# A change to a kernel

A Trainium2 kernel in Tile. Each change is traced through the code before it is run; then its result is given, and at the end why.

## The inputs

The reference program's inputs, by name, type and shape:

~~~text
x: float32 [4, 1024, 512]
ctx_768: float32 [4, 1024, 384]
L0_xattn_Wq: float32 [512, 1024]
L0_xattn_Wk: float32 [384, 1024]
L0_xattn_Wv: float32 [384, 1024]
L0_xattn_Wo: float32 [1024, 512]
L0_xattn_bo: float32 [512]
L0_xattn_gamma: float32 [512]
L0_xattn_beta: float32 [512]
L1_xattn_norm_w: float32 [512]
L1_xattn_wq: float32 [512, 512]
L1_xattn_wkv: float32 [384, 1024]
L1_xattn_wout: float32 [512, 512]
~~~

## The kernel

This version passes the check below.

~~~python
from contextlib import ExitStack
from itertools import chain
import numpy as np
import concourse.bass as bass
import concourse.tile as tile
from concourse import mybir
from concourse._compat import with_exitstack
from concourse.masks import make_identity
F32 = mybir.dt.float32
F32R = mybir.dt.float32r
AF = mybir.ActivationFunctionType
ALU = mybir.AluOpType
AX = mybir.AxisListType
P = 128
S = 1024
NT = S // P
DQ = 512
NQ = DQ // P
DC = 384
NC_ = DC // P
H = 16
HD0 = 64
INNER = H * HD0
NPAIR = INNER // P
HD1 = 32
NGRP = DQ // P
EPS = 1e-5
EPS_L2 = 1e-12
QB = 256
BUFS = {"stk": 5, "qst": 4, "e4": 8, "wo": 2, "os": 1, "hT": 4, "w": 2, "w3": 3, "raw": 1, "f0": 1, "f1": 2, "p4": 4, "in": 2}
R0, R1 = (0.5, 0), 1.3
SCALE1 = float(np.sqrt(np.float32(HD1)))
@with_exitstack
def xattn_kernel(ctx: ExitStack, tc: tile.TileContext, a: dict, out: bass.AP):
    nc = tc.nc
    x, c = a["x"], a["ctx_768"]
    B = x.shape[0]
    const = ctx.enter_context(tc.tile_pool(name="const", bufs=1))
    sb = ctx.enter_context(tc.tile_pool(name="sb", bufs=2))
    dram = ctx.enter_context(tc.tile_pool(name="dram", bufs=1, space=bass.MemoryType.DRAM))
    psum = ctx.enter_context(tc.tile_pool(name="psum", bufs=2, space=bass.MemoryType.PSUM))
    halves = []
    def bank(name, tag):
        if tag == "s":
            if not halves:
                two = psum.tile([P, 2, 512], F32, tag=tag, name=name)
                halves.extend((two[:, 1, :], two[:, 0, :]))
            return halves.pop()
        return psum.tile([P, 512], F32, tag=tag, bufs={"pe": 3, "acc": 1}[tag], name=name)
    def pair_(name, tag, dt=F32):
        return sb.tile([P, 2, 512], dt, tag=tag, bufs=BUFS[tag], name=name)
    def one(name, tag):
        return sb.tile([P, 512], F32, tag=tag, bufs=BUFS[tag], name=name)
    ident = const.tile([P, P], F32, name="ident")
    make_identity(nc, ident)
    ones = const.tile([P, HD0], F32, name="ones")
    nc.gpsimd.memset(ones, 1.0)
    nhalf = const.tile([P, 16], F32, name="nhalf")
    nc.gpsimd.memset(nhalf, -0.5)
    cols = const.tile([P, 3, NQ], F32, name="cols")
    for i, n in enumerate(("gamma", "beta", "norm_w")):
        nc.scalar.dma_start(cols[:, i, :], a[n])
    bo = const.tile([P, DQ], F32, name="bo")
    nc.scalar.dma_start(bo, a["bo"].partition_broadcast(P))
    cos = const.tile([P, NT, HD1], F32, name="cos")
    nc.scalar.dma_start(cos, a["cos"])
    sin = const.tile([P, NT, HD1], F32, name="sin")
    nc.scalar.dma_start(sin, a["sin"])
    def move(o, i):
        nc.sync.dma_start(o.bitcast(F32), i.bitcast(F32))
    def rsqrt(o, v):
        nc.gpsimd.tensor_tensor(o, v, nhalf[:, : v.shape[1]], ALU.pow)
    def split(hi, lo, src):
        nc.scalar.copy(hi, src)
        nc.vector.tensor_sub(lo, src, hi)
    kept = {}
    def weight(b, name, i, tag, j=0):
        key = f"{name}_{i}_{j}"
        w = pair_(f"w_{key}_{b}", tag, F32R)
        if key not in kept:
            raw = one(f"raw_{key}", "raw")
            if name in ("Wq", "Wk"):
                n = NQ if name == "Wq" else NC_
                src = a[name][:, i * P : (i + 1) * P].rearrange("(n p) m -> p n m", p=P)
                nc.sync.dma_start(raw[:, : n * P].rearrange("p (n m) -> p n m", n=n), src)
            else:
                n = 4
                nc.sync.dma_start(raw, a[name][i * P : (i + 1) * P, j * 512 : (j + 1) * 512])
            split(w[:, 0, : n * P], w[:, 1, : n * P], raw[:, : n * P])
            kept[key] = dram.tile([P, 2, n * P], F32R, name=f"d_{key}")
            move(kept[key], w[:, :, : n * P])
        else:
            move(w[:, :, : kept[key].shape[2]], kept[key])
        return w
    def product(pp, terms):
        n = len(terms)
        for i, (lh, ll, rh, rl) in enumerate(terms):
            nc.tensor.matmul(pp, lh, rh, start=i == 0, stop=False)
            nc.tensor.matmul(pp, lh, rl, start=False, stop=False)
            nc.tensor.matmul(pp, ll, rh, start=False, stop=i == n - 1)
    def by_columns(w, m, rhs, n):
        s = [slice(k * m, (k + 1) * m) for k in range(n)]
        return [(w[:, 0, s[k]], w[:, 1, s[k]], *rhs[k]) for k in range(n)]
    def rotated(b, t, pp, dst, name, tag, acc):
        hd = HD1 // 2
        def heads(ap):
            return ap.rearrange("p (h d) -> p h d", d=HD1)
        def spread(ap):
            return ap.to_broadcast([P, H, ap.shape[2]])
        c_, s_ = cos[:, t : t + 1, :], sin[:, t : t + 1, :]
        uw = pair_(f"{name}_uw", tag)
        u, w = uw[:, 0, :], uw[:, 1, :]
        nc.vector.tensor_mul(heads(u), heads(pp), spread(c_))
        nc.vector.tensor_mul(heads(w)[:, :, :hd], heads(pp)[:, :, hd:], spread(s_[:, :, :hd]))
        nc.vector.tensor_mul(heads(w)[:, :, hd:], heads(pp)[:, :, :hd], spread(s_[:, :, hd:]))
        nc.gpsimd.tensor_add(u, u, w)
        nc.scalar.activation(w, u, AF.Square)
        ss = sb.tile([P, H], F32, tag="ss", bufs=4, name=f"{name}_s")
        nc.vector.tensor_reduce(ss, heads(w), AX.X, ALU.add)
        sm = sb.tile([P, H], F32, tag="sm", bufs=4, name=f"{name}_m")
        nc.vector.tensor_scalar_max(sm, ss, EPS_L2 * EPS_L2)
        ri = sb.tile([P, H], F32, tag="ri", bufs=4, name=f"{name}_r")
        rsqrt(ri, sm)
        nc.vector.tensor_mul(heads(w), heads(u), ri.unsqueeze(2).to_broadcast([P, H, HD1]))
        def rest():
            pt = bank(f"{name}_t", acc)
            for g in range(NGRP):
                nc.tensor.transpose(pt[:, g * P : (g + 1) * P], w[:, g * P : (g + 1) * P], ident)
            hl = pair_(f"{name}_hl", tag, F32R)
            split(hl[:, 0, :], hl[:, 1, :], pt)
            for i in range(2):
                move(
                    dst[i, :, :, t * P : (t + 1) * P].rearrange("g p s -> p g s"),
                    hl[:, i, :].rearrange("p (g s) -> p g s", g=NGRP),
                )
        return rest
    def norm_T(b, h, layer, xt, tag, hTtag, acc):
        n = f"{layer}_{b}_{h}"
        rs = sb.tile([P, 4], F32, tag=f"rs{layer}", bufs=2, name=f"rs{n}")
        ve = sb.tile([P, 4], F32, tag=f"ve{layer}", bufs=2, name=f"ve{n}")
        mv = sb.tile([P, 4, 2], F32, tag=f"mv{layer}", bufs=2, name=f"mv{n}")
        if layer == 0:
            xh = xt
            for t in range(4):
                st = sb.tile([P, 6], F32, tag="st", bufs=2, name=f"st{n}_{t}")
                nc.vector.bn_stats(st, xt[t])
                nc.vector.bn_aggr(mv[:, t, :], st)
            nc.vector.tensor_scalar(ve, mv[:, :, 1], 1.0, EPS, ALU.mult, ALU.add)
            rsqrt(rs, ve)
            for t in range(4):
                nc.vector.tensor_scalar(xh[t], xt[t], mv[:, t, 0:1], rs[:, t : t + 1], ALU.subtract, ALU.mult)
        else:
            xp = [pair_(f"xh{n}_{t}", tag) for t in range(2)]
            xh = [xp[t // 2][:, t % 2, :] for t in range(4)]
            for t in range(4):
                nc.scalar.activation(xh[t], xt[t], AF.Square, accum_out=mv[:, t, 0:1])
            nc.vector.tensor_scalar(ve, mv[:, :, 0], 1.0 / DQ, EPS, ALU.mult, ALU.add)
            rsqrt(rs, ve)
            for t in range(4):
                nc.vector.tensor_scalar_mul(xh[t], xt[t], rs[:, t : t + 1])
        def rest(res):
            for k in range(NQ):
                pp = bank(f"pth{n}_{k}", acc)
                for t in range(4):
                    nc.tensor.transpose(pp[:, t * P : (t + 1) * P], xh[t][:, k * P : (k + 1) * P], ident)
                hT = pair_(f"hT{n}_{k}", hTtag, F32R)
                full = one(f"hf{n}_{k}", f"f{layer}")
                if layer == 0:
                    nc.vector.tensor_scalar(full, pp, cols[:, 0, k : k + 1], cols[:, 1, k : k + 1], ALU.mult, ALU.add)
                else:
                    nc.vector.tensor_scalar_mul(full, pp, cols[:, 2, k : k + 1])
                split(hT[:, 0, :], hT[:, 1, :], full)
                res.append((hT[:, 0, :], hT[:, 1, :]))
        return rest
    class Given:
        def __init__(g, b):
            g.layer0 = False
            g.q0 = [dram.tile([2, P, S], F32R, name=f"q0_{b}_{p}") for p in range(NPAIR)]
            g.k0 = [dram.tile([2, P, S], F32R, name=f"k0_{b}_{p}") for p in range(NPAIR)]
            g.v0 = dram.tile([P, NT, INNER], F32, name=f"v0_{b}")
            g.k1 = dram.tile([2, NGRP, P, S], F32R, name=f"k1_{b}")
            g.v1 = dram.tile([P, NT, DQ], F32, name=f"v1_{b}")
    def given(b, g):
        def keep(pp, dst, h, name):
            hl = pair_(name, "p4", F32R)
            split(hl[:, 0, :], hl[:, 1, :], pp)
            move(dst[:, :, h * 512 : (h + 1) * 512].rearrange("i p s -> p i s"), hl)
        def load(src, h, width, name):
            tiles = [pair_(f"{name}_{b}_{h}_{t}", "in") for t in range(2)]
            for t in range(2):
                r0 = (4 * h + 2 * t) * P
                nc.sync.dma_start(tiles[t][:, :, :width], src[b, r0 : r0 + 2 * P, :].rearrange("(t p) d -> p t d", p=P))
            return [tiles[t // 2][:, t % 2, :] for t in range(4)]
        ct = []
        raw = [load(c, h, DC, "c") for h in range(2)]
        yield
        for h in range(2):
            hi = sb.tile([P, NC_, 512], F32R, tag="ctx", bufs=4, name=f"ch_{b}_{h}")
            lo = sb.tile([P, NC_, 512], F32R, tag="ctx", bufs=4, name=f"cl_{b}_{h}")
            for k in range(NC_):
                pp = bank(f"ptc_{b}_{h}_{k}", "pe")
                for t in range(4):
                    nc.tensor.transpose(pp[:, t * P : (t + 1) * P], raw[h][t][:, k * P : (k + 1) * P], ident)
                split(hi[:, k, :], lo[:, k, :], pp)
            ct.append([(hi[:, k, :], lo[:, k, :]) for k in range(NC_)])
            yield
        hT = [[], []]
        def norm(h):
            later = norm_T(b, h, 0, load(x, h, DQ, "x0"), None, "hT", "pe")
            yield
            later(hT[h])
            yield
        def K():
            for p in range(NPAIR):
                w = weight(b, "Wk", p, "w")
                for h in range(2):
                    pp = bank(f"pk_{b}_{p}_{h}", "pe")
                    product(pp, by_columns(w, P, ct[h], NC_))
                    keep(pp, g.k0[p], h, f"k0_{b}_{p}_{h}")
                    yield
        def Q(h):
            for p in range(NPAIR):
                w = weight(b, "Wq", p, "w")
                pp = bank(f"pq_{b}_{p}_{h}", "pe")
                product(pp, by_columns(w, P, hT[h], NQ))
                keep(pp, g.q0[p], h, f"q0_{b}_{p}_{h}")
                yield
        def tokens(name, j, finish):
            w = [weight(b, name, k, "w3", j) for k in range(NC_)]
            for t in range(NT):
                pp = bank(f"p{name}_{b}_{j}_{t}", "pe")
                s = slice((t % 4) * P, (t % 4 + 1) * P)
                c_ = ct[t // 4]
                product(pp, [(c_[k][0][:, s], c_[k][1][:, s], w[k][:, 0, :], w[k][:, 1, :]) for k in range(NC_)])
                yield from finish(t, pp)
        def keep_v(dst, name):
            two = [None]
            def finish(t, pp):
                if t % 2 == 0:
                    two[0] = pair_(f"{name}_{t}", "p4")
                nc.any.tensor_copy(two[0][:, t % 2, :], pp)
                if t % 2 == 1:
                    nc.sync.dma_start(dst[:, t - 1 : t + 1, :], two[0])
                yield
            return finish
        def V(j):
            return tokens("Wv", j, keep_v(g.v0[:, :, j * 512 : (j + 1) * 512], f"v0_{b}_{j}"))
        def K1():
            rest = []
            def finish(t, pp):
                rest.append(rotated(b, t, pp, g.k1, f"k1_{b}_{t}", "p4", "pe"))
                yield
                if t:
                    rest[t - 1]()
            yield from tokens("wkv", 0, finish)
            yield
            rest[-1]()
        V1 = tokens("wkv", 1, keep_v(g.v1, f"v1_{b}"))
        n0, n1 = norm(0), norm(1)
        k0 = K()
        run(n0, 1)
        for i in range(16):
            if i == 6:
                run(n0, 1)
                yield
                run(n1, 1)
            run(k0, 1)
            yield
        if b == 0:
            yield from turns(Q(0), V(0))
            run(n1, 1)
            yield from turns(Q(1), V(1))
            g.layer0 = True
            yield from K1()
            yield from V1
        else:
            yield from turns(Q(0), K1())
            yield from V(0)
            run(n1, 1)
            yield from turns(Q(1), chain(V(1), V1))
            g.layer0 = True
    def stack0(src, heads, tok, order, name, tag):
        s = sb.tile([P, len(heads), tok.stop - tok.start], F32R, tag=tag, bufs=BUFS[tag], name=name)
        r = slice(heads[0] * HD0, (heads[-1] + 1) * HD0)
        for i, part in enumerate(order):
            move(s[i * HD0 : (i + 1) * HD0], src[part, r, tok].rearrange("(j d) s -> d j s", d=HD0))
        return s
    def attend0(b, g, xt):
        for t in range(NT):
            xt.append(sb.tile([P, DQ], F32, tag="x", bufs=8, name=f"x_{b}_{t}"))
            nc.sync.dma_start(xt[t], x[b, t * P : (t + 1) * P, :])
            nc.gpsimd.tensor_add(xt[t], xt[t], bo)
        for p in range(NPAIR):
            yield from pair0(b, p, g, xt)
    def pair0(b, p, g, xt):
        n = f"{b}_{p}"
        ks = [stack0(g.k0[p], (j,), slice(0, S), (0, 1), f"ks_{n}_{j}", "stk") for j in range(2)]
        v = sb.tile([P, NT, P], F32, tag="v", bufs=2, name=f"v_{n}")
        nc.sync.dma_start(v, g.v0[:, :, p * P : (p + 1) * P])
        wo = weight(b, "Wo", p, "wo")
        r = [slice(j * HD0, (j + 1) * HD0) for j in range(2)]
        for qb in range(S // QB):
            if qb % 2 == 0:
                tok = slice(qb * QB, (qb + 2) * QB)
                qs = [stack0(g.q0[p], (0, 1), tok, (o, 1 - o), f"q{o}_{n}_{qb}", "qst") for o in range(2)]
            eT = [
                [sb.tile([P, 4, QB], F32, tag="e4", bufs=BUFS["e4"], name=f"eT_{n}_{qb}_{j}_{g_}") for g_ in range(2)]
                for j in range(2)
            ]
            rT = None
            for i in range(QB // P):
                q0 = (qb % 2) * QB + i * P
                rb = sb.tile([P, P], F32, tag="rb", bufs=2, name=f"rb_{n}_{qb}_{i}")
                li = sb.tile([P, 2], F32, tag="li", bufs=4, name=f"li_{n}_{qb}_{i}")
                for j in range(2):
                    sc = psum.tile([P, S], F32, tag="s", name=f"s0_{n}_{qb}_{i}_{j}")
                    for o in range(2):
                        for kb in range(2):
                            nc.tensor.matmul(
                                sc[:, kb * 512 : (kb + 1) * 512],
                                qs[o][:, j, q0 : q0 + P],
                                ks[j][:, 0, kb * 512 : (kb + 1) * 512],
                                start=o == 0,
                                stop=o == 1,
                            )
                    m = sb.tile([P, 1], F32, tag="m", bufs=4, name=f"m_{n}_{qb}_{i}_{j}")
                    nc.vector.tensor_reduce(m, sc, AX.X, ALU.max, negate=True)
                    e = sb.tile([P, S], F32, tag="e4", bufs=BUFS["e4"], name=f"e0_{n}_{qb}_{i}_{j}")
                    l = sb.tile([P, 1], F32, tag="l", bufs=4, name=f"l_{n}_{qb}_{i}_{j}")
                    nc.scalar.activation(e, sc, AF.Exp, bias=m, accum_out=l)
                    nc.vector.reciprocal(li[:, j : j + 1], l)
                    nc.gpsimd.tensor_scalar(rb[:, r[j]], ones, li[:, j : j + 1], HD0**-0.5, ALU.mult, ALU.mult)
                    for g_ in range(2):
                        pp = bank(f"pe_{n}_{qb}_{i}_{j}_{g_}", "pe")
                        for k in range(4):
                            nc.tensor.transpose(
                                pp[:, k * P : (k + 1) * P], e[:, (4 * g_ + k) * P : (4 * g_ + k + 1) * P], ident
                            )
                        to = eT[j][g_][:, :, i * P : (i + 1) * P]
                        of = pp.rearrange("p (k q) -> p k q", q=P)
                        if g_ == 0:
                            nc.vector.tensor_copy(to, of)
                        else:
                            nc.scalar.copy(to, of)
                rT = rT if i else bank(f"rT_{n}_{qb}", "pe")
                nc.tensor.transpose(
                    rT[:, i * P : (i + 1) * P], rb, ident
                )
            vals = one(f"vals_{n}_{qb}", "f1")[:, :QB]
            nc.scalar.copy(vals, rT[:, :QB])
            av = bank(f"av_{n}_{qb}", "acc")
            for k in range(NT):
                for j in range(2):
                    nc.tensor.matmul(
                        av[r[j], :QB], v[:, k, r[j]], eT[j][k // 4][:, k % 4, :], start=k == 0, stop=k == NT - 1
                    )
            nc.vector.tensor_mul(vals, av[:, :QB], vals)
            vs = sb.tile([P, 2, QB], F32R, tag="vs", bufs=2, name=f"vs_{n}_{qb}")
            split(vs[:, 0, :], vs[:, 1, :], vals)
            add_projection(vs, wo, xt[qb * 2 : qb * 2 + 2], f"po0_{n}_{qb}")
            yield
    def add_projection(vs, w, xt, name, tag="acc", first=0):
        for i, x_ in enumerate(xt, first):
            pp = bank(f"{name}_{i}", tag)
            s = slice(i * P, (i + 1) * P)
            product(pp, [(vs[:, 0, s], vs[:, 1, s], w[:, 0, :], w[:, 1, :])])
            nc.vector.tensor_add(x_, x_, pp)
    def turns(*steps):
        steps = list(steps)
        while steps:
            for s in list(steps):
                if next(s, "end") == "end":
                    steps.remove(s)
                else:
                    yield
    def query1(b, xt, qd):
        w = [weight(b, "wq", k, "e4") for k in range(NQ)]
        rest = []
        for h in range(2):
            hT = []
            later = norm_T(b, h, 1, xt[4 * h : 4 * h + 4], "qst", "e4", "s")
            yield
            later(hT)
            yield
            for t in range(4):
                pp = bank(f"pq1_{b}_{h}_{t}", "s")
                s = slice(t * P, (t + 1) * P)
                product(pp, [(hT[k][0][:, s], hT[k][1][:, s], w[k][:, 0, :], w[k][:, 1, :]) for k in range(NQ)])
                rest.append(rotated(b, 4 * h + t, pp, qd, f"q1_{b}_{h}_{t}", "qst", "s"))
                yield
                if len(rest) > 1:
                    rest.pop(0)()
        yield
        rest.pop(0)()
    def stack1(src, g, heads, tok, is_k, name, tag):
        s = sb.tile([P, len(heads), tok.stop - tok.start], F32R, tag=tag, bufs=BUFS[tag], name=name)
        r = slice(heads[0] * HD1, (heads[-1] + 1) * HD1)
        for i in range(4):
            part = i // 2 if is_k else i % 2
            move(s[i * HD1 : (i + 1) * HD1], src[part, g, r, tok].rearrange("(j d) s -> d j s", d=HD1))
        return s
    def attend1(b, qd, kd, vd, xt):
        last = None
        for g in range(NGRP):
            n = f"{b}_{g}"
            ks = [stack1(kd, g, (j,), slice(0, S), True, f"k1s_{n}_{j}", "stk") for j in range(4)]
            v = sb.tile([P, NT, P], F32, tag="v", bufs=2, name=f"v1_{n}")
            nc.sync.dma_start(v, vd[:, :, g * P : (g + 1) * P])
            wo = weight(b, "wout", g, "wo")
            for qb in range(2):
                tok = slice(qb * 512, (qb + 1) * 512)
                qs = [stack1(qd, g, (2 * u, 2 * u + 1), tok, False, f"q1s_{n}_{qb}_{u}", "qst") for u in range(2)]
                av = bank(f"av1_{n}_{qb}", "acc")
                es = [pair_(f"es_{n}_{qb}_{u}", "e4") for u in range(2)]
                for k in range(NT):
                    for u in range(2):
                        e = es[u] if k == 0 else pair_(f"e1_{n}_{qb}_{k}_{u}", "e4")
                        sc = psum.tile([P, 2, 512], F32, tag="s", name=f"s1_{n}_{qb}_{k}_{u}")
                        for j in range(2):
                            kj = ks[2 * u + j][:, 0, k * P : (k + 1) * P]
                            nc.tensor.matmul(sc[:, j, :], kj, qs[u][:, j, :], start=True, stop=True)
                        nc.scalar.activation(e, sc, AF.Exp, scale=SCALE1)
                        for j in range(2):
                            r = slice((2 * u + j) * HD1, (2 * u + j + 1) * HD1)
                            nc.tensor.matmul(av[r, :], v[:, k, r], e[:, j, :], start=k == 0, stop=k == NT - 1)
                        if k:
                            nc.vector.tensor_add(es[u], es[u], e)
                    if last and next(last, "end") == "end":
                        last = None
                    yield
                last = finish1(n, qb, es, av, wo, xt)
        for _ in last:
            yield
        for t in range(NT):
            nc.sync.dma_start(out[b, t * P : (t + 1) * P, :], xt[t])
    def finish1(n, qb, es, av, wo, xt):
        o = one(f"o_{n}_{qb}", "f1")
        nc.scalar.copy(o, av)
        yield
        sums = bank(f"l1_{n}_{qb}", "pe")
        for j in range(4):
            nc.tensor.matmul(
                sums[j * HD1 : (j + 1) * HD1, :], ones[:, :HD1], es[j // 2][:, j % 2, :], start=True, stop=True
            )
        rc = one(f"rc_{n}_{qb}", "f1")
        nc.vector.reciprocal(rc, sums)
        nc.vector.tensor_mul(o, o, rc)
        vs = pair_(f"os_{n}_{qb}", "os", F32R)
        split(vs[:, 0, :], vs[:, 1, :], o)
        yield
        yield
        for i in range(2):
            add_projection(vs, wo, xt[qb * 4 + 2 * i : qb * 4 + 2 * i + 2], f"po1_{n}_{qb}", "pe", 2 * i)
            yield
    def run(steps, n):
        for _ in range(n):
            next(steps, None)
    def layer1(b, g, xt):
        qd = dram.tile([2, NGRP, P, S], F32R, name=f"q1_{b}")
        yield from query1(b, xt, qd)
        yield from attend1(b, qd, g.k1, g.v1, xt)
    def both(main, side, ratio):
        due = 0.0
        for _ in main:
            due += ratio
            while due >= 1:
                due -= 1
                next(side, None)
    batches = [Given(b) for b in range(B)]
    todo = [given(b, g) for b, g in enumerate(batches)]
    while not batches[0].layer0:
        next(todo[0])
    for b, g in enumerate(batches):
        xt = []
        nxt = todo[b + 1] if b + 1 < B else iter(())
        both(attend0(b, g, xt), chain(todo[b], nxt), R0[b > 0])
        for _ in todo[b]:
            pass
        both(layer1(b, g, xt), nxt, R1)
def _rope_tables():
    inv_freq = 1.0 / 10000.0 ** (np.arange(0, HD1, 2, dtype=np.float32) / HD1)
    freqs = np.einsum("i,j->ij", np.arange(S, dtype=np.float32), inv_freq)
    emb = np.concatenate([freqs, freqs], axis=-1)
    cos, sin = np.cos(emb).astype(np.float32), np.sin(emb).astype(np.float32)
    sin[:, : HD1 // 2] *= -1
    return [np.ascontiguousarray(v.reshape(NT, P, HD1).transpose(1, 0, 2)) for v in (cos, sin)]
def kernel(**inputs):
    import concourse.bacc as bacc
    from concourse.bass_utils import run_bass_kernel_spmd as run
    def by_feature(v):
        return np.ascontiguousarray(np.asarray(v).reshape(NQ, P).T)
    L0, L1 = "L0_xattn_", "L1_xattn_"
    given = {n: np.ascontiguousarray(inputs[n]) for n in ("x", "ctx_768")}
    given |= {n: np.ascontiguousarray(inputs[L0 + n]) for n in ("Wq", "Wk", "Wv", "Wo", "bo")}
    given |= {n: by_feature(inputs[L0 + n]) for n in ("gamma", "beta")}
    given |= {n: np.ascontiguousarray(inputs[L1 + n]) for n in ("wq", "wkv", "wout")}
    given["norm_w"] = by_feature(inputs[L1 + "norm_w"])
    given["cos"], given["sin"] = _rope_tables()
    nc = bacc.Bacc("TRN2", target_bir_lowering=False, num_devices=1)
    arrays = {f"in_{n}_dram": v for n, v in given.items()}
    aps = {n: nc.dram_tensor(f"in_{n}_dram", v.shape, F32, kind="ExternalInput").ap() for n, v in given.items()}
    out = nc.dram_tensor("out_0_dram", given["x"].shape, F32, kind="ExternalOutput").ap()
    with tile.TileContext(nc, schedule_with_timeline_sim=True) as tc:
        xattn_kernel(tc, aps, out)
    r = run(nc, [arrays], core_ids=[0])
    return r.results[0]["out_0_dram"]
~~~

## The check

Each version is built for the chip and then run in the instruction-level simulator with its race detector on. The run must end, and the outputs must be finite and agree with the reference within bounds. A version can fail by a data race, a semaphore race, a deadlock, NaN or inf, wrong values, a read of memory that it has not written, or a refusal by the build. The simulator fills memory that was never written with NaN and refuses most reads of bytes that still belong to an earlier tile. Tile gives a tile its slot at its first write; tiles of one tag take their slots in the order in which the code first writes them, while other ready work may be reordered; a deadlock over slots is found when the kernel is built.

## Change 1, to the kernel above

~~~diff
--- before.py
+++ after.py
@@ -1,4 +1,5 @@
 from contextlib import ExitStack
+from functools import partial
 from itertools import chain
 import numpy as np
 import concourse.bass as bass
@@ -27,8 +28,8 @@
 EPS = 1e-5
 EPS_L2 = 1e-12
 QB = 256
-BUFS = {"stk": 5, "qst": 4, "e4": 8, "wo": 2, "os": 1, "hT": 4, "w": 2, "w3": 3, "raw": 1, "f0": 1, "f1": 2, "p4": 4, "in": 2}
-R0, R1 = (0.5, 0), 1.3
+BUFS = {"stk": 5, "qst": 4, "e4": 8, "wo": 2, "os": 1, "hT": 4, "w": 5, "raw": 1, "f0": 1, "f1": 2, "p4": 4, "in": 2}
+R0, R1, NFIRST, QA, QR, TQ, QR1, QS = 0.16, 1.2, 1, 4, 1, "qst", 1.3, 8
 SCALE1 = float(np.sqrt(np.float32(HD1)))
 @with_exitstack
 def xattn_kernel(ctx: ExitStack, tc: tile.TileContext, a: dict, out: bass.AP):
@@ -92,6 +93,9 @@
         else:
             move(w[:, :, : kept[key].shape[2]], kept[key])
         return w
+    def together(first, last):
+        why = mybir.DependencyInfo(mybir.DependencyClass.Sync, mybir.DependencyReason.DATA)
+        tc.add_manual_dep(first.ins, last.ins.name, why, reason="column tiles side by side")
     def product(pp, terms):
         n = len(terms)
         for i, (lh, ll, rh, rl) in enumerate(terms):
@@ -101,7 +105,7 @@
     def by_columns(w, m, rhs, n):
         s = [slice(k * m, (k + 1) * m) for k in range(n)]
         return [(w[:, 0, s[k]], w[:, 1, s[k]], *rhs[k]) for k in range(n)]
-    def rotated(b, t, pp, dst, name, tag, acc):
+    def rotated(b, t, pp, dst, at, name, tag, acc):
         hd = HD1 // 2
         def heads(ap):
             return ap.rearrange("p (h d) -> p h d", d=HD1)
@@ -130,7 +134,7 @@
             split(hl[:, 0, :], hl[:, 1, :], pt)
             for i in range(2):
                 move(
-                    dst[i, :, :, t * P : (t + 1) * P].rearrange("g p s -> p g s"),
+                    dst[i, :, :, at * P : (at + 1) * P].rearrange("g p s -> p g s"),
                     hl[:, i, :].rearrange("p (g s) -> p g s", g=NGRP),
                 )
         return rest
@@ -226,7 +230,7 @@
                 keep(pp, g.q0[p], h, f"q0_{b}_{p}_{h}")
                 yield
         def tokens(name, j, finish):
-            w = [weight(b, name, k, "w3", j) for k in range(NC_)]
+            w = [weight(b, name, k, "w", j) for k in range(NC_)]
             for t in range(NT):
                 pp = bank(f"p{name}_{b}_{j}_{t}", "pe")
                 s = slice((t % 4) * P, (t % 4 + 1) * P)
@@ -248,7 +252,7 @@
         def K1():
             rest = []
             def finish(t, pp):
-                rest.append(rotated(b, t, pp, g.k1, f"k1_{b}_{t}", "p4", "pe"))
+                rest.append(rotated(b, t, pp, g.k1, t, f"k1_{b}_{t}", "p4", "pe"))
                 yield
                 if t:
                     rest[t - 1]()
@@ -266,7 +270,7 @@
                 run(n1, 1)
             run(k0, 1)
             yield
-        if b == 0:
+        if b < NFIRST:
             yield from turns(Q(0), V(0))
             run(n1, 1)
             yield from turns(Q(1), V(1))
@@ -290,16 +294,23 @@
             xt.append(sb.tile([P, DQ], F32, tag="x", bufs=8, name=f"x_{b}_{t}"))
             nc.sync.dma_start(xt[t], x[b, t * P : (t + 1) * P, :])
             nc.gpsimd.tensor_add(xt[t], xt[t], bo)
+        left = Left()
         for p in range(NPAIR):
-            yield from pair0(b, p, g, xt)
-    def pair0(b, p, g, xt):
+            yield from pair0(b, p, g, xt, left)
+        left.tile()
+        for _ in chain(left.block, left.next):
+            yield
+    class Left:
+        tile = staticmethod(lambda: None)
+        block = next = iter(())
+    def pair0(b, p, g, xt, left):
         n = f"{b}_{p}"
         ks = [stack0(g.k0[p], (j,), slice(0, S), (0, 1), f"ks_{n}_{j}", "stk") for j in range(2)]
         v = sb.tile([P, NT, P], F32, tag="v", bufs=2, name=f"v_{n}")
         nc.sync.dma_start(v, g.v0[:, :, p * P : (p + 1) * P])
         wo = weight(b, "Wo", p, "wo")
-        r = [slice(j * HD0, (j + 1) * HD0) for j in range(2)]
         for qb in range(S // QB):
+            after = left.next
             if qb % 2 == 0:
                 tok = slice(qb * QB, (qb + 2) * QB)
                 qs = [stack0(g.q0[p], (0, 1), tok, (o, 1 - o), f"q{o}_{n}_{qb}", "qst") for o in range(2)]
@@ -307,58 +318,63 @@
                 [sb.tile([P, 4, QB], F32, tag="e4", bufs=BUFS["e4"], name=f"eT_{n}_{qb}_{j}_{g_}") for g_ in range(2)]
                 for j in range(2)
             ]
-            rT = None
-            for i in range(QB // P):
-                q0 = (qb % 2) * QB + i * P
-                rb = sb.tile([P, P], F32, tag="rb", bufs=2, name=f"rb_{n}_{qb}_{i}")
-                li = sb.tile([P, 2], F32, tag="li", bufs=4, name=f"li_{n}_{qb}_{i}")
-                for j in range(2):
-                    sc = psum.tile([P, S], F32, tag="s", name=f"s0_{n}_{qb}_{i}_{j}")
-                    for o in range(2):
-                        for kb in range(2):
-                            nc.tensor.matmul(
-                                sc[:, kb * 512 : (kb + 1) * 512],
-                                qs[o][:, j, q0 : q0 + P],
-                                ks[j][:, 0, kb * 512 : (kb + 1) * 512],
-                                start=o == 0,
-                                stop=o == 1,
-                            )
-                    m = sb.tile([P, 1], F32, tag="m", bufs=4, name=f"m_{n}_{qb}_{i}_{j}")
-                    nc.vector.tensor_reduce(m, sc, AX.X, ALU.max, negate=True)
-                    e = sb.tile([P, S], F32, tag="e4", bufs=BUFS["e4"], name=f"e0_{n}_{qb}_{i}_{j}")
-                    l = sb.tile([P, 1], F32, tag="l", bufs=4, name=f"l_{n}_{qb}_{i}_{j}")
-                    nc.scalar.activation(e, sc, AF.Exp, bias=m, accum_out=l)
-                    nc.vector.reciprocal(li[:, j : j + 1], l)
-                    nc.gpsimd.tensor_scalar(rb[:, r[j]], ones, li[:, j : j + 1], HD0**-0.5, ALU.mult, ALU.mult)
-                    for g_ in range(2):
-                        pp = bank(f"pe_{n}_{qb}_{i}_{j}_{g_}", "pe")
-                        for k in range(4):
-                            nc.tensor.transpose(
-                                pp[:, k * P : (k + 1) * P], e[:, (4 * g_ + k) * P : (4 * g_ + k + 1) * P], ident
-                            )
-                        to = eT[j][g_][:, :, i * P : (i + 1) * P]
-                        of = pp.rearrange("p (k q) -> p k q", q=P)
-                        if g_ == 0:
-                            nc.vector.tensor_copy(to, of)
-                        else:
-                            nc.scalar.copy(to, of)
-                rT = rT if i else bank(f"rT_{n}_{qb}", "pe")
-                nc.tensor.transpose(
-                    rT[:, i * P : (i + 1) * P], rb, ident
-                )
-            vals = one(f"vals_{n}_{qb}", "f1")[:, :QB]
-            nc.scalar.copy(vals, rT[:, :QB])
-            av = bank(f"av_{n}_{qb}", "acc")
-            for k in range(NT):
-                for j in range(2):
-                    nc.tensor.matmul(
-                        av[r[j], :QB], v[:, k, r[j]], eT[j][k // 4][:, k % 4, :], start=k == 0, stop=k == NT - 1
-                    )
-            nc.vector.tensor_mul(vals, av[:, :QB], vals)
-            vs = sb.tile([P, 2, QB], F32R, tag="vs", bufs=2, name=f"vs_{n}_{qb}")
-            split(vs[:, 0, :], vs[:, 1, :], vals)
-            add_projection(vs, wo, xt[qb * 2 : qb * 2 + 2], f"po0_{n}_{qb}")
-            yield
+            ready = {}
+            rb = [sb.tile([P, P], F32, tag="rb", bufs=4, name=f"rb_{n}_{qb}_{i}") for i in range(2)]
+            for j in range(2):
+                for i in range(QB // P):
+                    m_ = f"{n}_{qb}_{i}_{j}"
+                    q0 = (qb % 2) * QB + i * P
+                    e = exponentials(m_, [qs[o][:, j, q0 : q0 + P] for o in range(2)], ks[j][:, 0, :], rb[i][:, R0_[j]])
+                    left.tile()
+                    next(left.block, None)
+                    left.tile = partial(transposed, m_, e, eT[j], slice(i * P, (i + 1) * P), ready)
+                    if (j, i) == (0, 0):
+                        left.block = after
+                    yield
+            left.next = finish0(f"{n}_{qb}", rb, v, eT, ready, wo, xt[qb * 2 : qb * 2 + 2])
+    R0_ = [slice(j * HD0, (j + 1) * HD0) for j in range(2)]
+    def exponentials(n, q, k, rb):
+        sc = psum.tile([P, S], F32, tag="s", name=f"s0_{n}")
+        for o in range(2):
+            for kb in range(2):
+                s = slice(kb * 512, (kb + 1) * 512)
+                nc.tensor.matmul(sc[:, s], q[o], k[:, s], start=o == 0, stop=o == 1)
+        m = sb.tile([P, 1], F32, tag="m", bufs=4, name=f"m_{n}")
+        nc.vector.tensor_reduce(m, sc, AX.X, ALU.max, negate=True)
+        e = sb.tile([P, S], F32, tag="e4", bufs=BUFS["e4"], name=f"e0_{n}")
+        l = sb.tile([P, 1], F32, tag="l", bufs=4, name=f"l_{n}")
+        nc.scalar.activation(e, sc, AF.Exp, bias=m, accum_out=l)
+        li = sb.tile([P, 1], F32, tag="li", bufs=4, name=f"li_{n}")
+        nc.vector.reciprocal(li, l)
+        nc.gpsimd.tensor_scalar(rb, ones, li, HD0**-0.5, ALU.mult, ALU.mult)
+        return e
+    def transposed(n, e, eT, s, ready):
+        for g_ in range(2):
+            pp = bank(f"pe_{n}_{g_}", "pe")
+            for k in range(4):
+                nc.tensor.transpose(pp[:, k * P : (k + 1) * P], e[:, (4 * g_ + k) * P : (4 * g_ + k + 1) * P], ident)
+            to = eT[g_][:, :, s]
+            of = pp.rearrange("p (k q) -> p k q", q=P)
+            ready[g_] = nc.scalar.copy(to, of) if g_ else nc.vector.tensor_copy(to, of)
+    def finish0(n, rb, v, eT, ready, wo, xt):
+        rT = bank(f"rT_{n}", "pe")
+        for i in range(2):
+            nc.tensor.transpose(rT[:, i * P : (i + 1) * P], rb[i], ident)
+        vals = one(f"vals_{n}", "f1")[:, :QB]
+        nc.scalar.copy(vals, rT[:, :QB])
+        av = bank(f"av_{n}", "acc")
+        for k in range(NT):
+            for j in range(2):
+                e = eT[j][k // 4][:, k % 4, :]
+                mm = nc.tensor.matmul(av[R0_[j], :QB], v[:, k, R0_[j]], e, start=k == 0, stop=k == NT - 1)
+                if j == 0:
+                    together(mm, ready[k // 4])
+        nc.vector.tensor_mul(vals, av[:, :QB], vals)
+        vs = sb.tile([P, 2, QB], F32R, tag="vs", bufs=1, name=f"vs_{n}")
+        split(vs[:, 0, :], vs[:, 1, :], vals)
+        yield
+        add_projection(vs, wo, xt, f"po0_{n}")
+        yield
     def add_projection(vs, w, xt, name, tag="acc", first=0):
         for i, x_ in enumerate(xt, first):
             pp = bank(f"{name}_{i}", tag)
@@ -373,23 +389,20 @@
                     steps.remove(s)
                 else:
                     yield
-    def query1(b, xt, qd):
-        w = [weight(b, "wq", k, "e4") for k in range(NQ)]
-        rest = []
-        for h in range(2):
-            hT = []
-            later = norm_T(b, h, 1, xt[4 * h : 4 * h + 4], "qst", "e4", "s")
-            yield
-            later(hT)
-            yield
-            for t in range(4):
-                pp = bank(f"pq1_{b}_{h}_{t}", "s")
-                s = slice(t * P, (t + 1) * P)
-                product(pp, [(hT[k][0][:, s], hT[k][1][:, s], w[k][:, 0, :], w[k][:, 1, :]) for k in range(NQ)])
-                rest.append(rotated(b, 4 * h + t, pp, qd, f"q1_{b}_{h}_{t}", "qst", "s"))
-                yield
-                if len(rest) > 1:
-                    rest.pop(0)()
+    def query1(b, h, xt, qd, w):
+        hT, rest = [], []
+        later = norm_T(b, h, 1, xt[4 * h : 4 * h + 4], "in", "hT", "pe")
+        yield
+        later(hT)
+        yield
+        for t in range(4):
+            pp = bank(f"pq1_{b}_{h}_{t}", "pe")
+            s = slice(t * P, (t + 1) * P)
+            product(pp, [(hT[k][0][:, s], hT[k][1][:, s], w[k][:, 0, :], w[k][:, 1, :]) for k in range(NQ)])
+            rest.append(rotated(b, 4 * h + t, pp, qd, t, f"q1_{b}_{h}_{t}", TQ, "pe"))
+            yield
+            if len(rest) > 1:
+                rest.pop(0)()
         yield
         rest.pop(0)()
     def stack1(src, g, heads, tok, is_k, name, tag):
@@ -408,23 +421,28 @@
             nc.sync.dma_start(v, vd[:, :, g * P : (g + 1) * P])
             wo = weight(b, "wout", g, "wo")
             for qb in range(2):
-                tok = slice(qb * 512, (qb + 1) * 512)
-                qs = [stack1(qd, g, (2 * u, 2 * u + 1), tok, False, f"q1s_{n}_{qb}_{u}", "qst") for u in range(2)]
+                qs = [stack1(qd[qb], g, (2 * u, 2 * u + 1), slice(0, 512), False, f"q1s_{n}_{qb}_{u}", "qst") for u in range(2)]
                 av = bank(f"av1_{n}_{qb}", "acc")
                 es = [pair_(f"es_{n}_{qb}_{u}", "e4") for u in range(2)]
                 for k in range(NT):
+                    es_k = []
                     for u in range(2):
                         e = es[u] if k == 0 else pair_(f"e1_{n}_{qb}_{k}_{u}", "e4")
+                        es_k.append(e)
                         sc = psum.tile([P, 2, 512], F32, tag="s", name=f"s1_{n}_{qb}_{k}_{u}")
                         for j in range(2):
                             kj = ks[2 * u + j][:, 0, k * P : (k + 1) * P]
                             nc.tensor.matmul(sc[:, j, :], kj, qs[u][:, j, :], start=True, stop=True)
-                        nc.scalar.activation(e, sc, AF.Exp, scale=SCALE1)
-                        for j in range(2):
-                            r = slice((2 * u + j) * HD1, (2 * u + j + 1) * HD1)
-                            nc.tensor.matmul(av[r, :], v[:, k, r], e[:, j, :], start=k == 0, stop=k == NT - 1)
+                        ready = nc.scalar.activation(e, sc, AF.Exp, scale=SCALE1)
+                    for j in range(4):
+                        r = slice(j * HD1, (j + 1) * HD1)
+                        e = es_k[j // 2][:, j % 2, :]
+                        mm = nc.tensor.matmul(av[r, :], v[:, k, r], e, start=k == 0, stop=k == NT - 1)
+                        if j == 0:
+                            together(mm, ready)
+                    for u in range(2):
                         if k:
-                            nc.vector.tensor_add(es[u], es[u], e)
+                            nc.vector.tensor_add(es[u], es[u], es_k[u])
                     if last and next(last, "end") == "end":
                         last = None
                     yield
@@ -455,28 +473,46 @@
     def run(steps, n):
         for _ in range(n):
             next(steps, None)
-    def layer1(b, g, xt):
-        qd = dram.tile([2, NGRP, P, S], F32R, name=f"q1_{b}")
-        yield from query1(b, xt, qd)
-        yield from attend1(b, qd, g.k1, g.v1, xt)
-    def both(main, side, ratio):
+    def weave(steps, others, start, ratio):
         due = 0.0
-        for _ in main:
+        for i, _ in enumerate(steps):
+            yield
+            due += ratio if i >= start else 0
+            while due >= 1:
+                due -= 1
+                next(others, None)
+    def main(b, g):
+        xt, w = [], []
+        qd = [dram.tile([2, NGRP, P, 512], F32R, name=f"q1_{b}_{h}") for h in range(2)]
+        def first():
+            w.extend(weight(b, "wq", k, "w") for k in range(NQ))
+            yield from query1(b, 0, xt, qd[0], w)
+        q = first()
+        yield from weave(attend0(b, g, xt), q, NPAIR * 16 - QA, QR)
+        for _ in q:
+            yield
+        q = query1(b, 1, xt, qd[1], w)
+        steps = weave(attend1(b, qd, g.k1, g.v1, xt), q, 0, QR1)
+        for _ in range(QS):
+            next(steps)
+        yield "layer 1"
+        yield from steps
+    batches = [Given(b) for b in range(B)]
+    todo = [given(b, g) for b, g in enumerate(batches)]
+    for b, g in enumerate(batches):
+        while not g.layer0:
+            next(todo[b])
+        nxt = todo[b + 1] if b + 1 < B else iter(())
+        due, ratio = 0.0, R0
+        for said in main(b, g):
+            if said == "layer 1":
+                for _ in todo[b]:
+                    pass
+                ratio = R1
             due += ratio
             while due >= 1:
                 due -= 1
-                next(side, None)
-    batches = [Given(b) for b in range(B)]
-    todo = [given(b, g) for b, g in enumerate(batches)]
-    while not batches[0].layer0:
-        next(todo[0])
-    for b, g in enumerate(batches):
-        xt = []
-        nxt = todo[b + 1] if b + 1 < B else iter(())
-        both(attend0(b, g, xt), chain(todo[b], nxt), R0[b > 0])
-        for _ in todo[b]:
-            pass
-        both(layer1(b, g, xt), nxt, R1)
+                next(todo[b] if ratio is R0 else nxt, None)
 def _rope_tables():
     inv_freq = 1.0 / 10000.0 ** (np.arange(0, HD1, 2, dtype=np.float32) / HD1)
     freqs = np.einsum("i,j->ij", np.arange(S, dtype=np.float32), inv_freq)
~~~

### Trace

1. The diff, hunk by hunk.
 - `BUFS`: tag `w` 2→5, `w3` removed. New constants `NFIRST, QA, QR, TQ, QR1, QS`; `R0, R1` change from `(0.5, 0), 1.3` to `0.16, 1.2`.
 - `together`: a manual Sync dependency between two instructions.
 - `rotated`: separate destination index `at`. K1 passes `t` for both.
 - `tokens`: tag `w`.
 - `attend0`/`pair0`: software pipeline through `Left`, `exponentials`, `transposed`, `finish0`. `rb` goes to 4 buffers, `vs` to 1, `li` becomes [P,1].
 - `query1`: one half per call, tags `in`, `hT`, `qst`, `pe`.
 - `attend1`: reads `qd[qb]`, and the four value matmuls are grouped.
 - Driver: `weave`, `main`, new top loop.

2. New names. `partial` is imported. `Left`, `R0_`, `exponentials` and `finish0` are locals of `xattn_kernel`, bound before the driver loop calls anything. `tile = staticmethod(lambda: None)` makes `left.tile()` legal before the instance attribute exists. `next` inside the class body does not shadow the builtin in `pair0`. No use of `w3` remains. `ratio is R0` compares the same float object until `ratio = R1`.

3. Pipeline order in `pair0`. Can `finish0` run before its last transpose? At the end of qb, `left.tile` holds tile (1,1) and `left.next = finish0(...)`. In the next qb, step (0,0) runs `exponentials`, then `left.tile()`, then sets `left.block = after`. Step (0,1) makes the first `next(left.block, None)`. So all four `transposed` calls precede it, and `ready` holds keys 0 and 1 from tile (1,1). Step (1,0) runs `add_projection`; step (1,1) exhausts the block. For the last qb of p=7, `left.tile()` and then `chain(left.block, left.next)` finish it.

4. Slots of `e4` (8). At a (0,1) step: four eT of the previous qb, e00, e01, and the two `eT[0]` written by `transposed`, which makes 8. The e00 slot frees after its transposes, and the four old eT free in `finish0`, which needs no further `e4`. Earlier, at (0,0), the count is 4 + e_prev + e00 = 6. There is no wait on a later tile, though the fit is exact. `rb`: two old plus two new at (0,1) is 4 of 4. `vs` with 1 buffer: its readers finish at (1,0), a whole block before the next write. `v` and `wo` with 2 cover pair p in use while p+1 is loaded.

5. Are `rb` columns all written before the transpose reads [P,P]? `rb[i][:, R0_[j]]` is written for j=0 and 1, each 64 columns, against `ones` [P,64]. Yes, by step (1,1).

6. PSUM. `acc` has one bank: `av` is read by `tensor_mul` in the same step, and the `po0` banks follow one step later; nothing else takes `acc` meanwhile. `pe` tiles are all consumed before the yield that follows them. Total banks: 2×2 + 3 + 1 = 8. Matmuls of `av[R0_[j]]` write different quadrants, so `start` at k=0 for each clears only its own; the Trainium skill's PSUM page makes the cleared region bank × written quadrants. The same holds for the four 32-row slices in `attend1`.

7. `together(mm, ready[k // 4])`. Does the edge make a cycle? The first argument is the instruction object and the second a name of an earlier one, so the matmul gains a wait on a copy traced before it. In `attend1` the matmul for j=0 waits for the u=1 Exp, whose data come only from score matmuls traced earlier. No cycle forms.

8. Does `query1(b, 0)` read finished xt? It starts at weave index `NPAIR * 16 - QA` = 124, the (0,0) step of p=7, qb=3. `finish0` for qb=0 and qb=1 was exhausted during qb=1 and qb=2. It reads `xt[0:4]` only, which are complete. `query1(b, 1)` reads `xt[4:8]` and is created after attend0 ends.

9. Is `qd[1]` written before it is read? `query1` has 7 yields, so 8 nexts. In `attend1`, qb=0 gives 8 steps; the resume before the ninth has made floor(8×1.3) = 10 nexts. By the seventh resume it is 9, so even `for _ in range(QS)` completes the query. `qs` for qb=1 is loaded after that. For h=0, `for _ in q: yield` drains it before attend1. Shapes: `dst[i, :, :, at * P : ...]` with at 0..3 fits 512; cos uses 4h+t.

10. Are `g.k1` and `g.v1` ready? The drain at "layer 1" comes after 8 attend1 steps, which is suspicious. For batch 0 the remaining work once `layer0` is True is K1 (9 yields) and V1 (8), of which the first yield was already consumed: 16 yields plus one ending next, 17 in all. Main yields before that: 128 + 2 from the last `finish0`, + 1 left in q = 131; 131×0.16 = 20.96, so 20 nexts. 20 ≥ 17, so both are complete by about step 107, before attend1.

11. `while not g.layer0: next(todo[b])` for b=1: the flag is set at the generator's end, so an unfinished one would raise StopIteration. Its yields: 1 + 2 + 17 + (8+9) + 8 + (8+16) = 69, so 70 nexts. Supply: attend1 has 64 + 5 = 69 steps, minus 8, plus the "layer 1" yield, 62; 62×1.2 = 74.4. The generator ends and the flag is set in time, with four to spare.

12. Tag `w` (5). `wq` takes 4 from step 124; batch 0's side work ended near step 107, and batch 1's begins after query1(1) is fully traced. Elsewhere three token weights plus rotating `Wq` tiles fit in five; slots come from a free pool, so a held weight does not block a freed neighbour.

13. Tag `qst` (4) in query1(1). Two are `qs`, held through qb=0. uw0 and uw1 take the other two; `hl0` is written after the transposes that read uw0, so it takes that slot; uw2 waits on hl0's DMA, traced earlier. During query1(0), two `qs` plus uw0 and uw1 fill four, and the `qs` release at step 127 is already traced when hl0 comes.

14. Tags `hT` and `in`: query1(0), query1(1), then the next batch's loads, strictly in turn. `f1` (2): `vals` lives inside one step, and `finish1` starts at g=0, qb=1, after query1(1). SBUF: `w` is the old 2+3, `rb` adds 1 KiB, `vs` drops 2 KiB, so no growth.

15. Weighing. No fault was met. The riskiest new access is the read of `qd[1]` in attend1's second block while its writer is woven in; the 10 nexts at `QR1` against the needed 8 close it. Next is `e4`, filled exactly to 8. The remaining doubt is the scheduler's treatment of the manual edges. The forecast is that the version passes.

Verdict before the run: it passes the check (chance of passing: 86 in 100).

### Result

The version passed the check.

## Why change 1 passed

A near version produced NaN or inf:

~~~text
NonfiniteError: v0_1_120 has 32768 nan elements, 25%
~~~

From that version to this one (the hunks that bear on the fault; 7 others are left out):

~~~diff
--- before.py
+++ after.py
@@ -29,6 +29,6 @@
 EPS_L2 = 1e-12
 QB = 256
-BUFS = {"stk": 5, "qst": 4, "e4": 8, "wo": 2, "os": 1, "hT": 4, "w": 2, "w3": 3, "raw": 1, "f0": 1, "f1": 2, "p4": 4, "in": 2}
-R0, R1 = (0.12, 0), 0.7
+BUFS = {"stk": 5, "qst": 4, "e4": 8, "wo": 2, "os": 1, "hT": 4, "w": 5, "raw": 1, "f0": 1, "f1": 2, "p4": 4, "in": 2}
+R0, R1, NFIRST, QA, QR, TQ, QR1, QS = 0.16, 1.2, 1, 4, 1, "qst", 1.3, 8
 SCALE1 = float(np.sqrt(np.float32(HD1)))
 @with_exitstack
@@ -478,26 +474,44 @@
         for _ in range(n):
             next(steps, None)
-    def layer1(b, g, xt):
-        qd = dram.tile([2, NGRP, P, S], F32R, name=f"q1_{b}")
-        yield from query1(b, xt, qd)
-        yield from attend1(b, qd, g.k1, g.v1, xt)
-    def both(main, side, ratio):
+    def weave(steps, others, start, ratio):
         due = 0.0
-        for _ in main:
+        for i, _ in enumerate(steps):
+            yield
+            due += ratio if i >= start else 0
+            while due >= 1:
+                due -= 1
+                next(others, None)
+    def main(b, g):
+        xt, w = [], []
+        qd = [dram.tile([2, NGRP, P, 512], F32R, name=f"q1_{b}_{h}") for h in range(2)]
+        def first():
+            w.extend(weight(b, "wq", k, "w") for k in range(NQ))
+            yield from query1(b, 0, xt, qd[0], w)
+        q = first()
+        yield from weave(attend0(b, g, xt), q, NPAIR * 16 - QA, QR)
+        for _ in q:
+            yield
+        q = query1(b, 1, xt, qd[1], w)
+        steps = weave(attend1(b, qd, g.k1, g.v1, xt), q, 0, QR1)
+        for _ in range(QS):
+            next(steps)
+        yield "layer 1"
+        yield from steps
+    batches = [Given(b) for b in range(B)]
+    todo = [given(b, g) for b, g in enumerate(batches)]
+    for b, g in enumerate(batches):
+        while not g.layer0:
+            next(todo[b])
+        nxt = todo[b + 1] if b + 1 < B else iter(())
+        due, ratio = 0.0, R0
+        for said in main(b, g):
+            if said == "layer 1":
+                for _ in todo[b]:
+                    pass
+                ratio = R1
             due += ratio
             while due >= 1:
                 due -= 1
-                next(side, None)
-    batches = [Given(b) for b in range(B)]
-    todo = [given(b, g) for b, g in enumerate(batches)]
-    while not batches[0].layer0:
-        next(todo[0])
-    for b, g in enumerate(batches):
-        xt = []
-        nxt = todo[b + 1] if b + 1 < B else iter(())
-        both(attend0(b, g, xt), chain(todo[b], nxt), R0[b > 0])
-        for _ in todo[b]:
-            pass
-        both(layer1(b, g, xt), nxt, R1)
+                next(todo[b] if ratio is R0 else nxt, None)
 def _rope_tables():
     inv_freq = 1.0 / 10000.0 ** (np.arange(0, HD1, 2, dtype=np.float32) / HD1)
~~~

The weakest place is batch 1's layer-0 data, traced as side work inside batch 0's layer 1 and read by `pair0` with no check there.

The near version had `R0, R1 = (0.12, 0), 0.7`. Its layer 1 yields 13 + 69 = 82 times, and 82×0.7 gives 57 advances of `given(1, g)`. That generator yields 45 times before the last `turns`, so 12 remain: six Q(1) and six V(1) steps. `keep_v` stores at odd t, so t = 6, 7 of columns 512 onward stay unwritten. `R0[b > 0]` is 0, so attend0 of batch 1 adds nothing, and the closing `for _ in todo[b]` comes after it. Likely the load `g.v0[:, :, p * P : (p + 1) * P]` at p = 4 met the hole: 128×2×128 = 32768, a quarter of 128×8×128, as the message says.

Here R1 is 1.2 over 62 yields, with 0.96 carried in `due`: 75 advances where 70 end the generator. `while not g.layer0` stands before each batch; on this branch a shortfall would raise StopIteration instead of reading the hole (not run). The first kernel was kept safe by 1.3: 106 advances. The rule comes from the code; the NaN fill is the checker's.

On a chip. No chip run of this version is shown, and a pass in the simulator leaves that open.

The trace in hindsight. The forecast was right. Step 11 decided it: 69 yields, 70 advances needed, and a flag set only at the generator's end. Its count is slightly off: "62×1.2 = 74.4" and "four to spare" leave out the 0.96 that `due` carries from 131×0.16 = 20.96, since `due` is not reset at "layer 1"; the total is 75.36, so 75 advances and five spare. Step 4's "a whole block before the next write" is also loose: from step (1,0) to the `vs` write at the next (0,1) is three steps, not four, but the order it rests on holds. Step 15 ranks `qd[1]` and `e4` above this supply, although the near version broke at the supply. The pass settles, for the build and simulator, step 15's open doubt about the manual edges.

To carry over. When a change alters yield counts or weave ratios, recount for each batch how many advances the side generator gets before the first load of its data, and find what happens if it falls short.
